# A change to a kernel

A Trainium2 kernel in raw Bass. Each change is traced through the code before it is run; then its result is given, and at the end why.

## The inputs

From the reference program:

~~~python
kernel_name = 'mk_flamingo_gated_d1_seqx_r8_3ce19a'
~~~

The reference program's inputs, by name, type and shape:

~~~text
x: float32 [64, 64, 128]
ctx_1024: float32 [64, 64, 128]
mask_Bx1xS2_if1: int32 [64, 1, 64]
g_xattn: float32 [1]
g_ffn: float32 [1]
L0_xattn_Wq: float32 [128, 128]
L0_xattn_bq: float32 [128]
L0_xattn_Wk: float32 [128, 128]
L0_xattn_bk: float32 [128]
L0_xattn_Wv: float32 [128, 128]
L0_xattn_bv: float32 [128]
L0_xattn_Wo: float32 [128, 128]
L0_xattn_bo: float32 [128]
L0_ffn_W1: float32 [8, 128, 512]
L0_ffn_b1: float32 [8, 512]
L0_ffn_W2: float32 [8, 512, 128]
L0_ffn_b2: float32 [8, 128]
L0_ffn_Wr: float32 [128, 8]
L0_ffn_br: float32 [8]
~~~

## The kernel

This version passes the check below. Parts that the changes do not touch are left out, as marked.

~~~python
import math
from contextlib import ExitStack
import numpy as np
import concourse.bass as bass
from concourse import mybir
F32 = mybir.dt.float32
F16 = mybir.dt.float16
I32 = mybir.dt.int32
ALU = mybir.AluOpType
ACT = mybir.ActivationFunctionType
AX = mybir.AxisListType
P = 128
B, S, D = 64, 64, 128
H, HD = 16, 8
T = B * S // P
NE, FF = 8, 512
FC = FF // P
NS = T + NE - 1
NA = 4
STK = 32
ROW_MAX, ROW_MASK = 24, 25
# ... lines 22 to 27 left out
RING = 4
C_ID, C_SEL, C_COS, C_SIN = 0, 128, 256, 512
C_IOTA, C_REV, C_TILE, C_PART, C_ONE, C_POW, C_EPS, NCF = 768, 896, 904, 936, 937, 953, 954, 955
K_ID, K_TRI, K_ONE, K_EXP, NCH = 0, 128, 256, 384, 384 + NE * P
def constants():
# ... lines 33 to 37 left out
    half = HD // 2
# ... lines 39 to 42 left out
    s = np.stack([-sin, sin], axis=-1).reshape(S, HD)
    f[:, C_COS:C_COS + 2 * D] = np.tile(c, (P // S, 2 * H))
    f[:, C_SIN:C_SIN + 2 * D] = np.tile(s, (P // S, 2 * H))
# ... lines 46 to 49 left out
    f[:, C_ONE:C_ONE + H] = 1
# ... lines 51 to 58 left out
        e[32 + i, i, :] = 1
    return f, h
def wait(eng, sem, n):
# ... lines 62 to 67 stand in the diff
    with stack:
        def sb(name, shape, dt=F32):
            return stack.enter_context(nc.sbuf_tensor(name, shape, dt))
        def sem(name):
            return stack.enter_context(nc.semaphore(name))
        cf = sb("cf", [P, NCF])
        ch = sb("ch", [P, NCH], F16)
        ident = cf[:, C_ID:C_ID + P]
        sel = cf[:, C_SEL:C_SEL + P]
        cos_t = cf[:, C_COS:C_COS + 2 * D]
        sin_t = cf[:, C_SIN:C_SIN + 2 * D]
        iota = cf[:, C_IOTA:C_IOTA + P]
        power = cf[:, C_POW:C_POW + 1]
        eps = cf[:, C_EPS:C_EPS + 1]
        ident_h = ch[:, K_ID:K_ID + P]
        tri_h = ch[:, K_TRI:K_TRI + P]
# ... lines 84 to 92 stand in the diff
        bv_bc = sb("bv_bc", [P, D])
        bo_col = sb("bo_col", [P, 1])
        c_tmp = sb("c_tmp", [P, D])
# ... lines 96 to 102 left out
        mask_f = sb("mask_f", [P, T])
        mask_b = sb("mask_b", [P, T])
        wr_f = sb("wr_f", [P, NE])
        wr_h = sb("wr_h", [P, 2, NE], F16)
        br_bc = sb("br_bc", [P, NE])
        w1_f = sb("w1_f", [P, 2, FF])
        w1_h = sb("w1_h", [P, NE, FF], F16)
        w1_l = sb("w1_l", [P, NE, FF], F16)
        w2_f = sb("w2_f", [P, NE, FC, D])
        b1_f = sb("b1_f", [P, FF])
        b1_h = sb("b1_h", [P, FF], F16)
        b2_f = sb("b2_f", [P, D])
        b2_h = sb("b2_h", [P, D], F16)
# ... lines 116 to 121 left out
        z = sb("z", [P, 2, D])
        zcT = sb("zcT", [P, 2, 2, D])
# ... lines 124 to 141 stand in the diff
        st6b = sb("st6b", [P, 2, 6])
        mvb = sb("mvb", [P, 2, 2])
        rstdb = sb("rstdb", [P, 2, 1])
        z2 = sb("z2", [P, 2, D])
        z2T = sb("z2T", [P, 2, 2, P], F16)
# ... lines 147 to 152 left out
        gate_h = sb("gate_h", [P, 2, T], F16)
# ... lines 154 to 157 left out
        oh = sb("oh", [P, T, NE], F16)
# ... lines 159 to 166 left out
        place = sb("place", [P, T, P], F16)
        pay = sb("pay", [P, T, 4, NS], F16)
        tile_h = sb("tile_h", [P, T], F16)
# ... lines 170 to 177 left out
        got_h = got[:, :, :].bitcast(F16)
        gT = sb("gT", [P, 2, 2, P], F16)
        hT = sb("hT", [P, 2, FC, P])
        fin = sb("fin", [P, RING, D])
        ps = [stack.enter_context(nc.psum_tensor(f"ps{i}", [P, 1024], F32)) for i in range(4)]
        bank = [ps[i // 2][:, 512 * (i % 2):512 * (i % 2) + 512] for i in range(8)]
        def f_ps_T(par):
            return bank[par][:, 0:P].bitcast(F16)
        ps_st = ps[0]
        ps_s = ps[1]
# ... lines 188 to 222 stand in the diff
        (f_idx, f_T, f_Tev, f_h, f_gelu, f_y, f_x2, f_fin, f_zero) = (sem(n) for n in (
            "ffn_index", "ffn_transposed", "ffn_copied", "ffn_hidden", "ffn_gelu", "ffn_y", "ffn_x2", "ffn_final",
            "ffn_zeroed"))
        f_got = [sem(f"ffn_gathered{i}") for i in range(RING)]
        f_st = [sem(f"ffn_scattered{i}") for i in range(RING)]
# ... lines 228 to 236 left out
        def tile_of(a, t):
            return a[:, bass.ds(t, 1), :].rearrange("p o n -> p (o n)")
        LAST_LAG = 7
        PRO = 8
        def pipeline(eng, step):
# ... lines 242 to 248 left out
        def stage(i, it, lag, u):
            looped = not isinstance(it, int)
            t0 = i - lag
            on_ = looped or 0 <= t0 < T
            rnd = u + t0 // RING if looped else t0 // RING
            return on_, it - lag, t0 % RING, t0 % 2, rnd
# ... lines 255 to 272 left out
        def _(sp):
            sp.dma_start(cf[:, :], const_f).then_inc(s_const, 16)
            sp.dma_start(x_all[:, 0:4, :], x_d[:, 0:4, :]).then_inc(s_x0, 16)
            sp.dma_start(ch[:, :], const_h).then_inc(s_const, 16)
            for n, w in enumerate((Wq, Wk, Wv, Wo)):
                sp.dma_start(w_nat[:, n, :], w).then_inc(s_wts, 16)
            sp.dma_start(mask_i[:, :], mask.rearrange("(t b) o s -> t (b o s)", b=2)).then_inc(s_wts, 16)
            sp.dma_start(bias_qk[:, 0:D], vec(bq).partition_broadcast(P)).then_inc(s_wts, 16)
            sp.dma_start(bias_qk[:, D:2 * D], vec(bk).partition_broadcast(P)).then_inc(s_wts, 16)
            sp.dma_start(bv_bc[:, :], vec(bv).partition_broadcast(P)).then_inc(s_wts, 16)
            sp.dma_start(bo_col[:, :], bo.rearrange("(p o) -> p o", o=1)).then_inc(s_wts, 16)
            sp.dma_start(gates[:, 0:1], vec(g_x).partition_broadcast(P)).then_inc(s_wts, 16)
            sp.dma_start(gates[:, 1:2], vec(g_f).partition_broadcast(P)).then_inc(s_wts, 16)
            sp.dma_start(wr_f[:, :], Wr).then_inc(s_wts, 16)
            sp.dma_start(br_bc[:, :], vec(br).partition_broadcast(P)).then_inc(s_wts, 16)
            sp.wait_ge(s_z0, 2)
            for r in (0, 32):
                sp.dma_start(b1_f[r:r + NE, :], b1).then_inc(s_bld, 16)
                sp.dma_start(b2_f[r:r + NE, :], b2).then_inc(s_bld, 16)
            sp.dma_start(x_all[:, 4:T, :], x_d[:, 4:T, :]).then_inc(s_x1, 16)
            def step(i, it, u):
# ... lines 294 to 311 stand in the diff
                    wait(sp, st_done, t - RING + 1)
                    for g in range(4):
                        r = slice(STK * g, STK * g + STK)
                        sp.dma_start(kbd[r, s, g // 2, :, g % 2, :],
                                     kT[r, par, :, :].rearrange("p a (b k) -> p (a b) k", b=2)).then_inc(kbd_ld[s], 16)
# ... lines 317 to 322 stand in the diff
            for s in range(RING):
                sp.wait_ge(row_st[s], 16 * T // RING)
        @block.gpsimd
        def _(pool):
            pool.memset(kbd[:, :, :, :, :, :], 0.0).then_inc(s_init, 1)
            pool.wait_ge(s_const, 32)
            pool.wait_ge(s_wts, 16 * 13)
            pool.tensor_tensor(bias_rot[:, :], bias_qk[:, :], cos_t, ALU.mult).then_inc(rope1, 1)
            pool.tensor_tensor(paired(bias_tmp[:, :]), swapped(bias_qk[:, :]), paired(sin_t), ALU.mult).then_inc(rope2, 1)
            pool.wait_ge(rope1, 1)
# ... lines 333 to 339 stand in the diff
                on_, t, s, par, rnd = stage(i, it, 0, u)
                if on_:
                    pool.wait_ge(bn_a, t + 1)
                    pool.tensor_tensor(rvar[:, par, 0:1], mv[:, par, 1:2], eps, ALU.add).then_inc(rv1, 1)
                    pool.wait_ge(rv1, t + 1)
                    pool.tensor_tensor(rstd[:, par, :], rvar[:, par, 0:1], power, ALU.pow).then_inc(rs1, 1)
                on_, t, s, par, rnd = stage(i, it, 5, u)
                if on_:
# ... lines 348 to 353 stand in the diff
                    wait(pool, hi_done, 2 * t - 2)
                    wait(pool, lo_done, 2 * t - 2)
                    pool.tensor_tensor(rot[:, par, :], qk[:, par, :], cos_t, ALU.mult).then_inc(rope1, 1)
                    pool.tensor_tensor(paired(rot_s[:, par, :]), swapped(qk[:, par, :]), paired(sin_t),
                                       ALU.mult).then_inc(rope2, 1)
                    pool.wait_ge(rope2, t + 2)
                    pool.tensor_tensor(rot[:, par, :], rot[:, par, :], rot_s[:, par, :], ALU.add).then_inc(rope3, 1)
                    pool.wait_ge(rope3, t + 2)
                    pool.tensor_tensor(rot[:, par, :], rot[:, par, :], bias_rot[:, :], ALU.add).then_inc(rope_done, 1)
                on_, t, s, par, rnd = stage(i, it, 5, u)
                if on_:
                    pool.wait_ge(bn2_a, t + 1)
                    pool.tensor_tensor(rvar[:, par, 1:2], mvb[:, par, 1:2], eps, ALU.add).then_inc(rv2, 1)
                    pool.wait_ge(rv2, t + 1)
                    pool.tensor_tensor(rstdb[:, par, :], rvar[:, par, 1:2], power, ALU.pow).then_inc(rs2, 1)
                on_, t, s, par, rnd = stage(i, it, 1, u)
                if on_:
# ... lines 371 to 379 stand in the diff
            for s in range(RING):
                pool.wait_ge(row_st[s], 16 * T // RING)
            def ffn(i, it, u):
                on_, t, s, par, rnd = fstage(i, it, 0, u)
                if on_:
# ... lines 385 to 390 stand in the diff
                        bounds_check=B * S - 1, oob_is_err=False).then_inc(f_got[s], 16)
# ... lines 392 to 397 stand in the diff
                        bounds_check=B * S - 1, oob_is_err=False).then_inc(f_st[s], 16)
            ffn_pipeline(pool, ffn)
            for s in range(RING):
                pool.wait_ge(f_st[s], 16 * len(range(s, NS, RING)))
        @block.scalar
# ... lines 403 to 417 stand in the diff
                if on_:
# ... lines 419 to 428 stand in the diff
                    act.wait_ge(s_w1ld[it % 2], 16 * (it // 2 + 1))
                    act.activation(w1_h[:, it, :], w1_f[:, it % 2, :], ACT.Copy, scale=W1_SCALE).then_inc(s_w1hi, 1)
                on_, t, s, par, rnd = stage(i, it, 1, u)
                if on_:
                    act.wait_ge(proj_done, t + 1)
                    wait(act, rope_done, t - 1)
                    act.activation(qk[:, par, :], ps_proj[:, 0:2 * D], ACT.Copy).then_inc(qk_ev, 1)
# ... lines 436 to 442 stand in the diff
                    wait(act, pv_done, t - RING + 1)
                    v_ps = ps_proj[:, 2 * D:3 * D].rearrange("p (j hh d) -> p j hh d", hh=2, d=HD)
                    for b in range(2):
                        for hh in range(2):
                            act.activation(vx[64 * hh:64 * hh + 64, s, b, :, 16 * hh:16 * hh + HD],
                                           v_ps[64 * b:64 * b + 64, :, hh, :], ACT.Copy).then_inc(v_ev, 1)
                on_, t, s, par, rnd = stage(i, it, 4, u)
                if on_:
                    act.wait_ge(st_done, t + 1)
# ... lines 452 to 457 stand in the diff
                    wait(act, lg_done, t - 1)
                    act.activation(z2T[:, par, :, :].rearrange("p a n -> p (a n)"), ps_z2, ACT.Copy).then_inc(z2T_ev, 1)
# ... lines 460 to 462 left out
            def ffn(i, it, u):
                on_, t, s, par, rnd = fstage(i, it, 2, u)
                if on_:
                    act.wait_ge(f_T, t + 1)
                    wait(act, f_h, t - 1)
                    act.activation(gT[:, par, :, :].rearrange("p a n -> p (a n)"), f_ps_T(par), ACT.Copy).then_inc(f_Tev, 1)
                on_, t, s, par, rnd = fstage(i, it, 3, u)
                if on_:
                    act.wait_ge(f_h, t + 1)
                    wait(act, f_y, t - 1)
                    act.activation(hT[:, par, :, :].rearrange("p c n -> p (c n)"), bank[2 + par], ACT.Gelu,
                                   scale=1.0 / W1_SCALE).then_inc(f_gelu, 1)
            ffn_pipeline(act, ffn)
        @block.tensor
# ... lines 477 to 493 stand in the diff
                    pe.wait_ge(z_rdy, t + 1)
                    pe.wait_ge(ctx_ld[s], rnd * 16 + 16)
                    wait(pe, zcT_ev, t)
                    wait(pe, z2T_ev, t - 5)
                    pe.transpose(ps_zc[:, 0:D], z[:, par, :], ident)
                    pe.transpose(ps_zc[:, D:2 * D], ctx_sb[:, s, :], ident).then_inc(zcT_done, 1)
                on_, t, s, par, rnd = stage(i, it, 4, u)
# ... lines 501 to 518 stand in the diff
                    pe.wait_ge(zcT_ev, t + 1)
                    wait(pe, v_ev, t * 4)
                    wait(pe, lg_ev, t - 6)
                    pe.matmul(ps_proj[:, 0:D], zcT[:, par, 0, :], wT[:, 0, :], start=True, stop=True)
                    pe.matmul(ps_proj[:, D:3 * D], zcT[:, par, 1, :], wT[:, 1:3, :].rearrange("p a n -> p (a n)"),
                              start=True, stop=True).then_inc(proj_done, 1)
                on_, t, s, par, rnd = stage(i, it, 5, u)
                if on_:
# ... lines 527 to 533 stand in the diff
                            c = (j // 4) * P + b * S
                            mm = pe.matmul(ps_o[r:r + 32, c:c + S], vx[:, s, b, j, :], pr[:, par, b, j, :],
                                           start=True, stop=True)
# ... lines 537 to 575 stand in the diff
                    wait(pe, z2T_ev, t)
                    pe.wait_ge(zcT_ev, t + 6 if not isinstance(t, int) else min(t + 6, T))
                    for n in range(2):
                        mm = pe.transpose(ps_z2[:, P * n:P * n + P], row_h[:, s, (2 + n) * D:(3 + n) * D], ident_h)
                    mm.then_inc(z2T_done, 1)
                on_, t, s, par, rnd = stage(i, it, 7, u)
                if on_:
                    pe.wait_ge(z2T_ev, t + 1)
                    pe.wait_ge(s_wrs, 2)
                    wait(pe, v_ev, t * 4 + 28 if not isinstance(t, int) else min(t * 4 + 28, 4 * T))
# ... lines 586 to 592 left out
            pe.matmul(bank[0][:, 0:T * NE], tri_h, ohf, start=True, stop=True)
            pe.matmul(bank[1][:, 0:T * NE], ones_h, ohf, start=True, stop=True).then_inc(r_pe, 1)
            pe.wait_ge(r_pay, 6)
            for t in range(T):
                mm = pe.matmul(bank[2][:, 0:4 * NS], place[:, t, :], pay[:, t, :, :].rearrange("p c n -> p (c n)"),
                               start=(t == 0), stop=(t == T - 1))
            mm.then_inc(r_pe, 1)
# ... lines 600 to 605 left out
            def ffn(i, it, u):
                on_, t, s, par, rnd = fstage(i, it, 2, u)
                if on_:
                    pe.wait_ge(f_got[s], rnd * 16 + 16)
                    wait(pe, f_Tev, t - 1)
                    for n in range(2):
                        mm = pe.transpose(f_ps_T(par)[:, P * n:P * n + P], got_h[:, s, (2 + n) * D:(3 + n) * D], ident_h)
                    mm.then_inc(f_T, 1)
                on_, t, s, par, rnd = fstage(i, it, 3, u)
                if on_:
# ... lines 616 to 618 left out
                    for c in range(FC):
                        o = bank[2 + par][:, P * c:P * c + P]
                        w_h = w1_h[:, bass.ds(e, 1), P * c:P * c + P].rearrange("p o n -> p (o n)")
                        w_l = w1_l[:, bass.ds(e, 1), P * c:P * c + P].rearrange("p o n -> p (o n)")
                        one = exp_h[:, bass.ds(e, 1), :].rearrange("p o n -> p (o n)")
# ... lines 624 to 626 left out
                        mm = pe.matmul(o, w_l, gT[:, par, 0, :], start=False, stop=True)
                    mm.then_inc(f_h, 1)
                on_, t, s, par, rnd = fstage(i, it, 4, u)
                if on_:
# ... lines 631 to 633 left out
                    o = bank[4 + par][:, 0:D]
                    one = exp_h[:, bass.ds(e, 1), :].rearrange("p o n -> p (o n)")
                    pe.matmul(o, one, b2_h[:, :], start=True, stop=False)
                    for c in range(FC):
                        mm = pe.matmul(o, hT[:, par, c, :], w2_f[:, bass.ds(e, 1), c, :].rearrange("p o n -> p (o n)"),
                                       start=False, stop=(c == FC - 1))
                    mm.then_inc(f_y, 1)
            ffn_pipeline(pe, ffn)
        @block.vector
# ... lines 643 to 660 stand in the diff
            dve.tensor_tensor(c_tmp[:, :], w_nat[:, 3, :], bv_bc[:, :], ALU.mult).then_inc(s_prep, 1)
            dve.wait_ge(s_prep, 1)
            dve.tensor_reduce(c_col[:, 0:1], c_tmp[:, :], AX.X, ALU.add).then_inc(s_prep, 1)
            dve.wait_ge(s_prep, 2)
            dve.wait_ge(s_tg, 1)
            dve.tensor_scalar(c_col[:, 1:2], c_col[:, 0:1], bo_col[:, :], tg[:, 0:1], ALU.add, ALU.mult).then_inc(s_prep, 1)
            dve.wait_ge(s_prep, 3)
            dve.tensor_scalar(c_bc[:, :], ones_h, c_col[:, 1:2], None, ALU.mult).then_inc(s_prep, 1)
            dve.tensor_copy(wr_h[:, 0, :], wr_f[:, :]).then_inc(s_wrs, 1)
            dve.wait_ge(s_wrs, 1)
            dve.tensor_tensor(wr_h[:, 1, :], wr_f[:, :], wr_h[:, 0, :], ALU.subtract).then_inc(s_wrs, 1)
            dve.wait_ge(s_bld, 64)
            dve.tensor_scalar(b1_h[:, :], b1_f[:, :], W1_SCALE, None, ALU.mult).then_inc(s_bh, 1)
            dve.tensor_copy(b2_h[:, :], b2_f[:, :]).then_inc(s_bh, 1)
            dve.wait_ge(s_bh, 2)
            lo = slice(32, 32 + NE)
# ... lines 677 to 683 stand in the diff
            def ring_wait(sems, t, u, back, per):
                i_, it_ = t
                looped = not isinstance(it_, int)
                t0 = i_ - back
                if looped or t0 >= 0:
                    n = (u + t0 // RING if looped else t0 // RING) + 1
                    dve.wait_ge(sems[t0 % RING], n * per)
            def step(i, it, u):
                on_, t, s, par, rnd = stage(i, it, 0, u)
                if on_:
                    if isinstance(it, int) and it == 4:
# ... lines 695 to 706 stand in the diff
                    ring_wait(kbd_ld, (i - 2, it), u, 2, 64)
                    dve.tensor_copy(kT[:, par, :, :].rearrange("p a n -> p (a n)"), ps_stk[:, NA * P:2 * NA * P]
                                    ).then_inc(k_ev, 1)
                on_, t, s, par, rnd = stage(i, it, 0, u)
                if on_:
                    dve.wait_ge(rs1, t + 1)
                    wait(dve, zcT_done, t - 1)
                    dve.tensor_scalar(z[:, par, :], tile_of(x_all, t), mv[:, par, 0:1], rstd[:, par, :],
                                      ALU.subtract, ALU.mult).then_inc(z_rdy, 1)
                if isinstance(it, int) and it < NE:
                    dve.wait_ge(s_w1hi, it + 1)
                    dve.scalar_tensor_tensor(out=w1_l[:, it, :], in0=w1_f[:, it % 2, :], scalar=W1_SCALE,
# ... lines 719 to 738 stand in the diff
                    dve.wait_ge(xg_done, t + 1)
                    wait(dve, row_st[s], rnd * 16)
                    wait(dve, z2T_done, t - RING + 1)
                    dve.scalar_tensor_tensor(out=row[:, s, 0:D], in0=ps_op, scalar=tg[:, 0:1], in1=xg[:, par, :],
                                             op0=ALU.mult, op1=ALU.add).then_inc(x2_done, 1)
# ... lines 744 to 776 stand in the diff
                    dve.tensor_tensor(tile_of(logit, t), ps_lg, br_bc[:, :], ALU.add).then_inc(lg_ev, 1)
            pipeline(dve, step)
# ... lines 779 to 783 left out
            def bc(a, n):
                return a.rearrange("p (t o) -> p t o", o=1).broadcast_to([P, T, n])
            def over_t(a, n):
                return a.rearrange("p (o n) -> p o n", o=1).broadcast_to([P, T, n])
# ... lines 788 to 791 left out
            dve.tensor_tensor(ldif[:, :, :], logit[:, :, :], bc(lmax[:, :], NE), ALU.subtract).then_inc(r_dif, 1)
            then(dve.tensor_tensor(eq[:, :, :], logit[:, :, :], bc(lmax[:, :], NE), ALU.is_equal))
            then(dve.tensor_tensor(cand[:, :, :], eq[:, :, :], over_t(cf[:, C_REV:C_REV + NE], NE), ALU.mult))
# ... lines 795 to 836 left out
            for c, v in ((1, tile_h[:, :]), (2, gate_h[:, 0, :]), (3, gate_h[:, 1, :])):
                dve.tensor_tensor(pay[:, :, c, :], pay[:, :, 0, :], bc(v, NS), ALU.mult).then_inc(r_pay, 1)
# ... lines 839 to 841 left out
            then(dve.tensor_tensor(te_c[:, :, :],
                                   cf[0:1, C_IOTA:C_IOTA + NS].rearrange("p (n o) -> p n o", o=1).broadcast_to([1, NS, NE - 1]),
                                   base[0:1, 1, 5:4 + NE].rearrange("p (o n) -> p o n", o=1).broadcast_to([1, NS, NE - 1]),
# ... lines 845 to 848 left out
            got_ps = bank[2][:, 0:4 * NS].rearrange("p (c n) -> p c n", c=4)
            then(dve.tensor_copy(idx[:, 0, :], got_ps[:, 0, :]))
            then(dve.tensor_scalar(idx[:, 1, :], idx[:, 0, :], 0.0, OUT_OF_RANGE, ALU.is_equal, ALU.mult))
            then(dve.scalar_tensor_tensor(out=idx[:, 2, :], in0=got_ps[:, 1, :], scalar=float(P), in1=idx[:, 1, :],
                                          op0=ALU.mult, op1=ALU.add))
# ... lines 854 to 857 left out
            then(dve.tensor_scalar(slot_gate[:, 0, :], slot_gate[:, 1, :], tg[:, 1:2], None, ALU.mult))
            dve.memset(got[:, :, :], 0.0).then_inc(f_zero, 1)
            dve.engine_nop().then_inc(r_tiles, 1)
            def ffn(i, it, u):
                on_, t, s, par, rnd = fstage(i, it, 0, u)
# ... lines 863 to 873 stand in the diff
                if on_:
                    dve.wait_ge(f_y, t + 1)
                    dve.wait_ge(f_x2, t + 1)
                    dve.scalar_tensor_tensor(out=fin[:, s, :], in0=bank[4 + par][:, 0:D],
                                             scalar=slot_gate[:, 0, bass.ds(t, 1)], in1=fin[:, s, :],
                                             op0=ALU.mult, op1=ALU.add).then_inc(f_fin, 1)
# ... lines 880 to 883 left out
def kernel(**inputs):
# ... lines 885 to 893 left out
    rows = nc.dram_tensor("rows", (B * S, ROW), F32, kind="Internal").ap()
# ... lines 895 to 898 left out
~~~

## The check

Each version is built for the chip and then run in the instruction-level simulator with its race detector on. The run must end, and the outputs must be finite and agree with the reference within bounds. A version can fail by a data race, a semaphore race, a deadlock, NaN or inf, wrong values, a read of memory that it has not written, or a refusal by the build. The simulator fills memory that was never written with NaN and refuses most reads of bytes that still belong to an earlier tile.

## Change 1, to the kernel above

~~~diff
--- before.py
+++ after.py
@@ -62,6 +62,8 @@
     if isinstance(n, int) and n <= 0:
         return
     eng.wait_ge(sem, n)
+def alone(eng, sem, n):
+    eng.wait_ge(sem, n)
 def build(nc, x, ctx_in, mask, g_x, g_f, Wq, bq, Wk, bk, Wv, bv, Wo, bo, W1, b1, W2, b2, Wr, br,
           const_f, const_h, rows, out):
     stack = ExitStack()
@@ -84,9 +86,7 @@
         ones_h = ch[:, K_ONE:K_ONE + P]
         exp_h = ch[:, K_EXP:].rearrange("p (e n) -> p e n", e=NE)
         w_nat = sb("w_nat", [P, 4, D])
-        wo_pad = sb("wo_pad", [P, H, 16])
-        wT = sb("wT", [P, 3, D])
-        woT = sb("woT", [P, 2, D])
+        wT = sb("wT", [P, 4, D])
         bias_qk = sb("bias_qk", [P, 2 * D])
         bias_rot = sb("bias_rot", [P, 2 * D])
         bias_tmp = sb("bias_tmp", [P, 2 * D])
@@ -124,18 +124,19 @@
         qk = sb("qk", [P, 2, 2 * D])
         rot = sb("rot", [P, 2, 2 * D])
         rot_s = sb("rot_s", [P, 2, 2 * D])
-        stk = sb("stk", [P, 2, 2, H, STK], F16)
+        stq = sb("stq", [P, RING, H, STK], F16)
+        stk = sb("stk", [P, 2, H, STK], F16)
         kT = sb("kT", [P, 2, NA, P], F16)
         qT = sb("qT", [P, RING, NA, P], F16)
+        q2T = sb("q2T", [P, 2, NA, P], F16)
         kbd = sb("kbd", [P, RING, 2, 2 * NA, 2, S], F16)
         vx = sb("vx", [P, RING, 2, 8, 32])
         mx = sb("mx", [P, 2, H])
-        nm = sb("nm", [P, 2, H], F16)
-        nmT = sb("nmT", [H, 2, P], F16)
         pr = sb("pr", [P, 2, 2, 8, S])
         oT = sb("oT", [P, 2, 2, P])
-        rden = sb("rden", [P, 2, 2, P])
-        on = sb("on", [P, 2, 2, P])
+        rden = sb("rden", [P, 2, H])
+        on = sb("on", [P, 2, D])
+        onT = sb("onT", [P, 2, P])
         xg = sb("xg", [P, 2, D])
         row = sb("row", [P, RING, ROW])
         row_h = row[:, :, :].bitcast(F16)
@@ -188,35 +189,35 @@
         ps_zc = bank[4][:, 0:2 * D]
         ps_z2 = bank[4][:, 256:384].bitcast(F16)
         ps_stk = bank[5].bitcast(F16)
-        ps_den = bank[5][:, 0:2 * P]
+        ps_oT = bank[5][:, 0:2 * P]
+        ps_onT = bank[5][:, 256:256 + P]
         ps_proj = bank[6][:, 0:3 * D]
         ps_lg = bank[6][:, 384:384 + NE]
-        ps_mT = bank[7][0:H, 0:64].bitcast(F16)
-        ps_o = bank[7][:, 64:64 + 2 * P]
-        ps_op = bank[7][:, 320:320 + D]
+        ps_q2 = bank[7][:, 0:2 * P].bitcast(F16)
+        ps_o = bank[7][:, 256:256 + 2 * P]
+        ps_op = bank[7][:, 0:D]
         s_const, s_wts, s_x0, s_x1, s_w1hi, s_w1lo, s_w2ld, s_bld = (sem(n) for n in (
             "const_loaded", "weights_loaded", "x_first_loaded", "x_loaded", "w1_hi_made", "w1_lo_made", "w2_loaded",
             "expert_biases_loaded"))
         s_w1ld = [sem(f"w1_loaded{i}") for i in range(2)]
         s_z0, s_wrs, s_bh, s_mb = sem("zeroed"), sem("router_split"), sem("expert_biases_split"), sem("mask_bias_made")
-        s_init, s_wop, s_mn, s_prep, s_setT, s_setE, s_tg = (sem(n) for n in (
-            "buffers_zeroed", "wo_padded", "mask_ready", "setup_steps", "setup_transposed", "setup_copied", "gates_ready"))
+        s_init, s_mn, s_prep, s_setT, s_setE, s_tg = (sem(n) for n in (
+            "buffers_zeroed", "mask_ready", "setup_steps", "setup_transposed", "setup_copied", "gates_ready"))
         ctx_ld = [sem(f"ctx_loaded{i}") for i in range(RING)]
         kbd_ld = [sem(f"kbd_loaded{i}") for i in range(RING)]
-        max_ld = [sem(f"max_loaded{i}") for i in range(RING)]
         row_st = [sem(f"row_stored{i}") for i in range(RING)]
         (bn_s, bn_a, rs1, z_rdy, zcT_done, zcT_ev, proj_done, qk_ev, v_ev, rope1, rope2, rope3, rope_done,
-         hi_done, lo_done, stk_done, k_ev, q_ev, s_done, mx_done, nm_done, mT_done, mT_ev, st_done, p_rdy,
-         pv_done, o_ev, den_done, rden_done, on_done, op_done, xg_done, x2_done, bn2_s, bn2_a, rs2, z2_done,
+         hi_done, lo_done, stk_done, k_ev, q_ev, s_done, mx_done, nm_done, q2_done, q2_ev, st_done, p_rdy,
+         pv_done, o_ev, oT_done, rden_done, on_done, onT_done, onT_ev, op_done, xg_done, x2_done, bn2_s, bn2_a, rs2, z2_done,
          zh_done, zl_done, z2T_done, z2T_ev, lg_done, lg_ev) = (sem(n) for n in (
              "stats", "mean_var", "rstd_made", "z_made", "zc_transposed", "zc_copied", "projected", "qk_copied",
              "v_copied", "rope_cos", "rope_sin", "rope_sum", "rope_made", "hi_made", "lo_made",
              "stacks_transposed", "k_copied", "q_copied", "scores_made", "max_made", "negmax_made",
-             "max_transposed", "max_copied", "scoresT_made", "probs_made", "pv_made", "o_copied",
-             "den_made", "rden_made", "o_normalised", "attn_projected", "xg_made", "x2_made", "stats2",
+             "q2_transposed", "q2_copied", "scoresT_made", "probs_made", "pv_made", "o_copied",
+             "o_transposed", "rden_made", "o_normalised", "on_transposed", "on_copied", "attn_projected", "xg_made", "x2_made", "stats2",
              "mean_var2", "rstd2_made", "z2_made", "z2_hi_made", "z2_lo_made", "z2_transposed", "z2_copied",
              "logits_made", "logits_copied"))
-        rv1, rv2 = sem("var_eps"), sem("var_eps2")
+        rv1, rv2, mrow = sem("var_eps"), sem("var_eps2"), sem("max_row_cleared")
         km_done, kb_done, f_io = sem("keys_masked"), sem("mask_rows_made"), sem("ffn_index_out")
         r_dif, r_oh, r_pay = sem("route_differences"), sem("route_onehot"), sem("route_payload")
         r_step, r_exp, r_pe, r_tiles = (sem(n) for n in ("route_step", "route_exp", "route_products", "route_tiles"))
@@ -294,18 +295,13 @@
                 on_, t, s, par, rnd = stage(i, it, 0, u)
                 if on_:
                     wait(sp, zcT_done, t - RING + 1)
+                    alone(sp, s_const, 16)
                     sp.dma_start(ctx_sb[:, s, :], ctx_d[bass.ds(t, 1), :, :].rearrange("o p d -> (o p) d")
                                  ).then_inc(ctx_ld[s], 16)
                 if isinstance(it, int) and it < NE:
                     wait(sp, s_w1lo, it - 1)
                     sp.dma_start(w1_f[:, it % 2, :], W1[it]).then_inc(s_w1ld[it % 2], 16)
                     sp.dma_start(w2_f[:, it, :, :], W2[it].rearrange("(c p) d -> p c d", p=P)).then_inc(s_w2ld, 16)
-                on_, t, s, par, rnd = stage(i, it, 4, u)
-                if on_:
-                    sp.wait_ge(mT_ev, t + 1)
-                    for a in range(NA):
-                        sp.dma_start(qT[ROW_MAX:P:STK, s, a, :], nmT[4 * a:4 * a + 4, par, :]
-                                     ).then_inc(max_ld[s], 16)
                 on_, t, s, par, rnd = stage(i, it, 2, u)
                 if on_:
                     sp.wait_ge(k_ev, t + 1)
@@ -317,6 +313,7 @@
                 on_, t, s, par, rnd = stage(i, it, 6, u)
                 if on_:
                     sp.wait_ge(zl_done, t + 1)
+                    alone(sp, s_const, 16)
                     sp.dma_start(rows_d[bass.ds(t, 1), :, :].rearrange("o p n -> (o p) n"), row[:, s, :]
                                  ).then_inc(row_st[s], 16)
             pipeline(sp, step)
@@ -333,7 +330,7 @@
             pool.wait_ge(rope2, 1)
             pool.tensor_tensor(bias_rot[:, :], bias_rot[:, :], bias_tmp[:, :], ALU.add).then_inc(rope3, 1)
             pool.wait_ge(rope3, 1)
-            pool.wait_ge(s_setE, 7)
+            pool.wait_ge(s_setE, 6)
             pool.wait_ge(s_x0, 16)
             pool.wait_ge(s_x1, 16)
             def step(i, it, u):
@@ -348,6 +345,9 @@
                     wait(pool, x2_done, t - 1)
                     pool.tensor_tensor(xg[:, par, :], tile_of(x_all, t), attn_c[:, :], ALU.add).then_inc(xg_done, 1)
                 on_, t, s, par, rnd = stage(i, it, 1, u)
+                if on_:
+                    wait(pool, q2_done, t - RING + 1)
+                    pool.memset(stq[:, s, :, ROW_MAX:ROW_MAX + 1], 0.0).then_inc(mrow, 1)
                 if on_:
                     pool.wait_ge(qk_ev, t + 1)
                     pool.wait_ge(rope1, t + 1)
@@ -371,9 +371,9 @@
                     pool.wait_ge(hi_done, 2 * t + 2)
                     q_f = rot[:, par, 0:D].rearrange("p (h d) -> p h d", d=HD)
                     k_f = rot[:, par, D:2 * D].rearrange("p (h d) -> p h d", d=HD)
-                    pool.tensor_tensor(stk[:, par, 0, :, 16:24], q_f, stk[:, par, 0, :, 0:8], ALU.subtract
+                    pool.tensor_tensor(stq[:, s, :, 16:24], q_f, stq[:, s, :, 0:8], ALU.subtract
                                        ).then_inc(lo_done, 1)
-                    pool.tensor_tensor(stk[:, par, 1, :, 8:16], k_f, stk[:, par, 1, :, 0:8], ALU.subtract
+                    pool.tensor_tensor(stk[:, par, :, 8:16], k_f, stk[:, par, :, 0:8], ALU.subtract
                                        ).then_inc(lo_done, 1)
             pipeline(pool, step)
             pool.wait_ge(f_zero, 1)
@@ -385,6 +385,7 @@
                     pool.wait_ge(f_idx, t + 1)
                     wait(pool, f_x2, t - RING + 1)
                     wait(pool, f_T, t - RING + 1)
+                    alone(pool, s_const, 32)
                     pool.indirect_dma_start(
                         out=got[:, s, :], out_offset=None, in_=rows,
                         in_offset=bass.IndirectOffsetOnAxis(ap=idx_s[:, s:s + 1], axis=0),
@@ -392,6 +393,7 @@
                 on_, t, s, par, rnd = fstage(i, it, 4, u)
                 if on_:
                     pool.wait_ge(f_fin, t + 1)
+                    alone(pool, s_const, 32)
                     pool.indirect_dma_start(
                         out=out_d, out_offset=bass.IndirectOffsetOnAxis(ap=idx_o[:, s:s + 1], axis=0),
                         in_=fin[:, s, :], in_offset=None,
@@ -403,15 +405,12 @@
         def _(act):
             act.wait_ge(s_wts, 16 * 13)
             act.activation(tg[:, :], gates[:, :], ACT.Tanh).then_inc(s_tg, 1)
-            for n in range(3):
+            for n in range(4):
                 act.wait_ge(s_setT, n + 1)
                 act.activation(wT[:, n, :], bank[n][:, 0:D], ACT.Copy).then_inc(s_setE, 1)
-            for n in range(2):
-                act.wait_ge(s_setT, n + 4)
-                act.activation(woT[:, n, :], bank[3 + n][:, 0:D], ACT.Copy).then_inc(s_setE, 1)
+            act.wait_ge(s_setT, 5)
+            act.activation(mask_f[:, :], bank[5][:, 0:T], ACT.Copy).then_inc(s_setE, 1)
             act.wait_ge(s_setT, 6)
-            act.activation(mask_f[:, :], bank[5][:, 0:T], ACT.Copy).then_inc(s_setE, 1)
-            act.wait_ge(s_setT, 7)
             act.activation(attn_c[:, :], bank[6][:, 0:D], ACT.Copy).then_inc(s_setE, 1)
             def step(i, it, u):
                 on_, t, s, par, rnd = stage(i, it, 1, u)
@@ -419,10 +418,15 @@
                     act.wait_ge(zcT_done, t + 1)
                     wait(act, proj_done, t - 1)
                     act.activation(zcT[:, par, :, :].rearrange("p a n -> p (a n)"), ps_zc, ACT.Copy).then_inc(zcT_ev, 1)
+                on_, t, s, par, rnd = stage(i, it, 4, u)
+                if on_:
+                    act.wait_ge(q2_done, t + 1)
+                    wait(act, st_done, t - 1)
+                    act.activation(q2T[:, par, :, :].rearrange("p a n -> p (a n)"), ps_q2, ACT.Copy).then_inc(q2_ev, 1)
                 on_, t, s, par, rnd = stage(i, it, 2, u)
                 if on_:
                     act.wait_ge(k_ev, t + 1)
-                    wait(act, st_done, t - RING + 1)
+                    wait(act, s_done, t - RING + 1)
                     act.activation(qT[:, s, :, :].rearrange("p a n -> p (a n)"), ps_stk[:, 0:NA * P], ACT.Copy
                                    ).then_inc(q_ev, 1)
                 if isinstance(it, int) and it < NE:
@@ -436,7 +440,7 @@
                 on_, t, s, par, rnd = stage(i, it, 5, u)
                 if on_:
                     act.wait_ge(pv_done, t + 1)
-                    wait(act, on_done, t - 1)
+                    wait(act, oT_done, t - 1)
                     act.activation(oT[:, par, :, :].rearrange("p a n -> p (a n)"), ps_o, ACT.Copy).then_inc(o_ev, 1)
                 on_, t, s, par, rnd = stage(i, it, 1, u)
                 if on_:
@@ -452,6 +456,11 @@
                     wait(act, pv_done, t - 1)
                     act.activation(pr[:, par, :, :, :].rearrange("p b j q -> p (b j q)"), ps_st[:, :], ACT.Exp,
                                    scale=SCALE).then_inc(p_rdy, 1)
+                on_, t, s, par, rnd = stage(i, it, 5, u)
+                if on_:
+                    act.wait_ge(onT_done, t + 1)
+                    wait(act, op_done, t - 1)
+                    act.activation(onT[:, par, :], ps_onT, ACT.Copy).then_inc(onT_ev, 1)
                 on_, t, s, par, rnd = stage(i, it, 6, u)
                 if on_:
                     act.wait_ge(z2T_done, t + 1)
@@ -477,17 +486,13 @@
         def _(pe):
             pe.wait_ge(s_const, 32)
             pe.wait_ge(s_wts, 16 * 13)
-            for n in range(3):
+            for n in range(4):
                 pe.transpose(bank[n][:, 0:D], w_nat[:, n, :], ident).then_inc(s_setT, 1)
-            pe.wait_ge(s_wop, 2)
-            for n in range(2):
-                pe.transpose(bank[3 + n][:, 0:D], wo_pad[:, 8 * n:8 * n + 8, :].rearrange("p h c -> p (h c)"), ident
-                             ).then_inc(s_setT, 1)
             pe.wait_ge(s_mn, 2)
             pe.transpose(bank[5][:, 0:T], mask_n[:, :], cf[0:T, C_ID:C_ID + T]).then_inc(s_setT, 1)
             pe.wait_ge(s_prep, 4)
             pe.matmul(bank[6][:, 0:D], c_bc[:, :], ident, start=True, stop=True).then_inc(s_setT, 1)
-            pe.wait_ge(s_setE, 7)
+            pe.wait_ge(s_setE, 6)
             def step(i, it, u):
                 on_, t, s, par, rnd = stage(i, it, 1, u)
                 if on_:
@@ -501,18 +506,23 @@
                 if on_:
                     pe.wait_ge(nm_done, t + 1)
                     wait(pe, x2_done, t - 1)
-                    pe.transpose(ps_mT, nm[:, par, :], ident_h).then_inc(mT_done, 1)
+                    for a in range(NA):
+                        mm = pe.transpose(ps_q2[:, P * a:P * a + P],
+                                          stq[:, s, 4 * a:4 * a + 4, :].rearrange("p h r -> p (h r)"), ident_h)
+                    mm.then_inc(q2_done, 1)
                 on_, t, s, par, rnd = stage(i, it, 2, u)
                 if on_:
                     pe.wait_ge(lo_done, 2 * t + 2)
                     pe.wait_ge(hi_done, 2 * t + 2)
-                    wait(pe, rden_done, t - 3)
+                    wait(pe, onT_ev, t - 3)
+                    pe.wait_ge(mrow, t + 1)
                     wait(pe, q_ev, t)
                     for w in range(2):
                         for a in range(NA):
                             c = (w * NA + a) * P
+                            src = stk[:, par, :, :] if w else stq[:, s, :, :]
                             mm = pe.transpose(ps_stk[:, c:c + P],
-                                              stk[:, par, w, 4 * a:4 * a + 4, :].rearrange("p h r -> p (h r)"), ident_h)
+                                              src[:, 4 * a:4 * a + 4, :].rearrange("p h r -> p (h r)"), ident_h)
                     mm.then_inc(stk_done, 1)
                 on_, t, s, par, rnd = stage(i, it, 1, u)
                 if on_:
@@ -527,7 +537,7 @@
                     pe.wait_ge(p_rdy, t + 1)
                     pe.wait_ge(v_ev, t * 4 + 4)
                     wait(pe, x2_done, t)
-                    wait(pe, mT_ev, t + 2 if not isinstance(t, int) else min(t + 2, T))
+                    wait(pe, q2_ev, t + 2 if not isinstance(t, int) else min(t + 2, T))
                     for b in range(2):
                         for j in range(8):
                             r = 32 * (j % 4)
@@ -537,39 +547,50 @@
                     mm.then_inc(pv_done, 1)
                 on_, t, s, par, rnd = stage(i, it, 4, u)
                 if on_:
-                    pe.wait_ge(max_ld[s], rnd * 64 + 64)
+                    pe.wait_ge(q2_ev, t + 1)
                     wait(pe, p_rdy, t)
                     for b in range(2):
                         for j in range(8):
                             mm = pe.matmul(ps_st[:, 512 * b + S * j:512 * b + S * j + S],
                                            kbd[:, s, j % 2, 2 * (j // 2) + b, :, :].rearrange("p h k -> p (h k)"),
-                                           qT[:, s, j // 2, S * b:S * b + S], start=True, stop=True)
+                                           q2T[:, par, j // 2, S * b:S * b + S], start=True, stop=True)
                     mm.then_inc(st_done, 1)
                 on_, t, s, par, rnd = stage(i, it, 5, u)
                 if on_:
                     pe.wait_ge(o_ev, t + 1)
-                    wait(pe, rden_done, t)
+                    wait(pe, onT_ev, t)
                     wait(pe, q_ev, t + 4 if not isinstance(t, int) else min(t + 4, T))
                     for n in range(2):
-                        mm = pe.matmul(ps_den[:, P * n:P * n + P], sel, oT[:, par, n, :], start=True, stop=True)
-                    mm.then_inc(den_done, 1)
-                on_, t, s, par, rnd = stage(i, it, 3, u)
-                if on_:
-                    pe.wait_ge(kbd_ld[s], rnd * 64 + 64)
-                    pe.wait_ge(q_ev, t + 1)
-                    wait(pe, mx_done, t)
-                    for j in range(8):
+                        mm = pe.transpose(ps_oT[:, P * n:P * n + P], oT[:, par, n, :], ident)
+                    mm.then_inc(oT_done, 1)
+                def scores(t, s, par, rnd, half):
+                    if half == 0:
+                        pe.wait_ge(kbd_ld[s], rnd * 64 + 64)
+                        pe.wait_ge(q_ev, t + 1)
+                        wait(pe, mx_done, t)
+                    for j in range(4 * half, 4 * half + 4):
                         for b in range(2):
                             mm = pe.matmul(ps_s[S * b:S * b + S, P * j:P * j + P], qT[:, s, j // 2, S * b:S * b + S],
-                                           kbd[:, s, j % 2, 2 * (j // 2) + b, :, :].rearrange("p h k -> p (h k)"), start=True, stop=True)
-                    mm.then_inc(s_done, 1)
+                                           kbd[:, s, j % 2, 2 * (j // 2) + b, :, :].rearrange("p h k -> p (h k)"),
+                                           start=True, stop=True)
+                    if half == 1:
+                        mm.then_inc(s_done, 1)
+                on_, t, s, par, rnd = stage(i, it, 3, u)
+                if on_:
+                    scores(t, s, par, rnd, 0)
                 on_, t, s, par, rnd = stage(i, it, 5, u)
                 if on_:
                     pe.wait_ge(on_done, t + 1)
+                    pe.transpose(ps_onT, on[:, par, :], ident).then_inc(onT_done, 1)
+                on_, t, s, par, rnd = stage(i, it, 3, u)
+                if on_:
+                    scores(t, s, par, rnd, 1)
+                on_, t, s, par, rnd = stage(i, it, 5, u)
+                if on_:
+                    pe.wait_ge(onT_ev, t + 1)
+                    pe.wait_ge(q2_ev, t + 2 if not isinstance(t, int) else min(t + 2, T))
                     pe.wait_ge(o_ev, t + 1)
-                    for n in range(2):
-                        mm = pe.matmul(ps_op, on[:, par, n, :], woT[:, n, :], start=(n == 0), stop=(n == 1))
-                    mm.then_inc(op_done, 1)
+                    pe.matmul(ps_op, onT[:, par, :], wT[:, 3, :], start=True, stop=True).then_inc(op_done, 1)
                 on_, t, s, par, rnd = stage(i, it, 6, u)
                 if on_:
                     pe.wait_ge(zl_done, t + 1)
@@ -643,18 +664,16 @@
         def _(dve):
             dve.memset(b1_f[:, :], 0.0).then_inc(s_z0, 1)
             dve.memset(b2_f[:, :], 0.0).then_inc(s_z0, 1)
-            dve.memset(stk[:, :, :, :, :], 0.0).then_inc(s_z0, 1)
+            dve.memset(stk[:, :, :, :], 0.0).then_inc(s_z0, 1)
+            dve.memset(stq[:, :, :, :], 0.0).then_inc(s_z0, 1)
             dve.memset(vx[:, :, :, :, :], 0.0).then_inc(s_z0, 1)
-            dve.memset(wo_pad[:, :, :], 0.0).then_inc(s_wop, 1)
-            dve.wait_ge(s_z0, 4)
-            dve.memset(stk[:, :, 0, :, ROW_MASK:ROW_MASK + 1], 1.0).then_inc(s_z0, 1)
-            dve.memset(stk[:, :, 1, :, ROW_MAX:ROW_MAX + 1], 1.0).then_inc(s_z0, 1)
+            dve.wait_ge(s_z0, 5)
+            dve.memset(stq[:, :, :, ROW_MASK:ROW_MASK + 1], 1.0).then_inc(s_z0, 1)
+            dve.memset(stk[:, :, :, ROW_MAX:ROW_MAX + 1], 1.0).then_inc(s_z0, 1)
             for hh in range(2):
                 dve.memset(vx[64 * hh:64 * hh + 64, :, :, :, 16 * hh + HD:16 * hh + HD + 1], 1.0).then_inc(s_z0, 1)
             dve.wait_ge(s_wts, 16 * 13)
             dve.wait_ge(s_const, 32)
-            dve.wait_ge(s_wop, 1)
-            dve.tensor_copy(wo_pad[:, :, 0:HD], w_nat[:, 3, :].rearrange("p (h d) -> p h d", d=HD)).then_inc(s_wop, 1)
             dve.tensor_copy(mask_n[:, :], mask_i[:, :]).then_inc(s_mn, 1)
             dve.wait_ge(s_mn, 1)
             dve.tensor_scalar(mask_n[:, :], mask_n[:, :], 0.0, None, ALU.not_equal).then_inc(s_mn, 1)
@@ -677,7 +696,7 @@
             dve.scalar_tensor_tensor(out=b1_h[lo, :], in0=b1_f[lo, :], scalar=W1_SCALE, in1=b1_h[lo, :],
                                      op0=ALU.mult, op1=ALU.subtract).then_inc(s_bh, 1)
             dve.tensor_tensor(b2_h[lo, :], b2_f[lo, :], b2_h[lo, :], ALU.subtract).then_inc(s_bh, 1)
-            dve.wait_ge(s_setE, 6)
+            dve.wait_ge(s_setE, 5)
             dve.tensor_scalar(mask_b[:, :], mask_f[:, :], 1.0, -MASKED, ALU.subtract, ALU.mult).then_inc(s_mb, 1)
             dve.wait_ge(s_mb, 1)
             dve.wait_ge(s_x0, 16)
@@ -695,12 +714,19 @@
                         dve.wait_ge(s_x1, 16)
                     dve.bn_stats(st6[:, par, :], tile_of(x_all, t)).then_inc(bn_s, 1)
                     dve.wait_ge(bn_s, t + 1)
+                    alone(dve, s_const, 32)
                     dve.bn_aggr(mv[:, par, :], st6[:, par, :]).then_inc(bn_a, 1)
-                on_, t, s, par, rnd = stage(i, it, 4, u)
-                if on_:
-                    dve.wait_ge(mT_done, t + 1)
-                    ring_wait(max_ld, (i - 4, it), u, 2, 64)
-                    dve.tensor_copy(nmT[:, par, :], ps_mT).then_inc(mT_ev, 1)
+                on_, t, s, par, rnd = stage(i, it, 6, u)
+                if on_:
+                    dve.wait_ge(rs2, t + 1)
+                    wait(dve, zl_done, t - 1)
+                    dve.tensor_scalar(z2[:, par, :], row[:, s, 0:D], mvb[:, par, 0:1], rstdb[:, par, :],
+                                      ALU.subtract, ALU.mult).then_inc(z2_done, 1)
+                    dve.wait_ge(z2_done, t + 1)
+                    dve.tensor_copy(row_h[:, s, 2 * D:3 * D], z2[:, par, :]).then_inc(zh_done, 1)
+                    dve.wait_ge(zh_done, t + 1)
+                    dve.tensor_tensor(row_h[:, s, 3 * D:4 * D], z2[:, par, :], row_h[:, s, 2 * D:3 * D], ALU.subtract
+                                      ).then_inc(zl_done, 1)
                 on_, t, s, par, rnd = stage(i, it, 2, u)
                 if on_:
                     dve.wait_ge(stk_done, t + 1)
@@ -719,20 +745,39 @@
                                              in1=w1_h[:, it, :], op0=ALU.mult, op1=ALU.subtract).then_inc(s_w1lo, 1)
                 on_, t, s, par, rnd = stage(i, it, 5, u)
                 if on_:
-                    dve.wait_ge(den_done, t + 1)
+                    dve.wait_ge(oT_done, t + 1)
                     wait(dve, on_done, t - 1)
-                    dve.reciprocal(rden[:, par, :, :].rearrange("p a n -> p (a n)"), ps_den).then_inc(rden_done, 1)
+                    o_ps = ps_oT.rearrange("p (h c) -> p h c", c=16)
+                    dve.reciprocal(rden[:, par, :], o_ps[:, :, HD]).then_inc(rden_done, 1)
                     dve.wait_ge(rden_done, t + 1)
-                    wait(dve, op_done, t - 1)
-                    dve.tensor_tensor(on[:, par, :, :], oT[:, par, :, :], rden[:, par, :, :], ALU.mult).then_inc(on_done, 1)
+                    wait(dve, onT_done, t - 1)
+                    dve.tensor_tensor(on[:, par, :].rearrange("p (h d) -> p h d", d=HD), o_ps[:, :, 0:HD],
+                                      rden[:, par, :].rearrange("p (h o) -> p h o", o=1).broadcast_to([P, H, HD]),
+                                      ALU.mult).then_inc(on_done, 1)
+                on_, t, s, par, rnd = stage(i, it, 1, u)
+                if on_:
+                    dve.wait_ge(rope_done, t + 1)
+                    wait(dve, stk_done, t - 1)
+                    wait(dve, q2_done, t - RING + 1)
+                    q_f = rot[:, par, 0:D].rearrange("p (h o d) -> p h o d", d=HD, o=1)
+                    k_f = rot[:, par, D:2 * D]
+                    dve.tensor_scalar(k_f, k_f, mask_f[:, bass.ds(t, 1)], None, ALU.mult).then_inc(km_done, 1)
+                    dve.tensor_copy(stq[:, s, :, 0:16].rearrange("p h (c d) -> p h c d", c=2),
+                                    q_f.broadcast_to([P, H, 2, HD])).then_inc(hi_done, 1)
+                    dve.tensor_scalar(stk[:, par, :, ROW_MASK], cf[:, C_ONE:C_ONE + H], mask_b[:, bass.ds(t, 1)],
+                                      None, ALU.mult).then_inc(kb_done, 1)
+                    dve.wait_ge(km_done, t + 1)
+                    k_hi = stk[:, par, :, 0:32].rearrange("p h (c d) -> p h c d", c=2)[:, :, :, 0:HD]
+                    dve.tensor_copy(k_hi, k_f.rearrange("p (h o d) -> p h o d", d=HD, o=1).broadcast_to([P, H, 2, HD])
+                                    ).then_inc(hi_done, 1)
                 on_, t, s, par, rnd = stage(i, it, 3, u)
                 if on_:
                     dve.wait_ge(s_done, t + 1)
                     dve.tensor_reduce(mx[:, par, :], ps_s[:, :].rearrange("p (h k) -> p h k", k=S), AX.X, ALU.max
                                       ).then_inc(mx_done, 1)
                     dve.wait_ge(mx_done, t + 1)
-                    wait(dve, mT_done, t - 1)
-                    dve.tensor_scalar(nm[:, par, :], mx[:, par, :], -1.0, None, ALU.mult).then_inc(nm_done, 1)
+                    dve.wait_ge(stk_done, t + 1)
+                    dve.tensor_scalar(stq[:, s, :, ROW_MAX], mx[:, par, :], -1.0, None, ALU.mult).then_inc(nm_done, 1)
                 on_, t, s, par, rnd = stage(i, it, 5, u)
                 if on_:
                     dve.wait_ge(op_done, t + 1)
@@ -744,33 +789,8 @@
                     dve.wait_ge(x2_done, t + 1)
                     dve.bn_stats(st6b[:, par, :], row[:, s, 0:D]).then_inc(bn2_s, 1)
                     dve.wait_ge(bn2_s, t + 1)
+                    alone(dve, s_const, 32)
                     dve.bn_aggr(mvb[:, par, :], st6b[:, par, :]).then_inc(bn2_a, 1)
-                on_, t, s, par, rnd = stage(i, it, 1, u)
-                if on_:
-                    dve.wait_ge(rope_done, t + 1)
-                    wait(dve, stk_done, t - 1)
-                    q_f = rot[:, par, 0:D].rearrange("p (h o d) -> p h o d", d=HD, o=1)
-                    k_f = rot[:, par, D:2 * D]
-                    dve.tensor_scalar(k_f, k_f, mask_f[:, bass.ds(t, 1)], None, ALU.mult).then_inc(km_done, 1)
-                    dve.tensor_copy(stk[:, par, 0, :, 0:16].rearrange("p h (c d) -> p h c d", c=2),
-                                    q_f.broadcast_to([P, H, 2, HD])).then_inc(hi_done, 1)
-                    dve.tensor_scalar(stk[:, par, 1, :, ROW_MASK], cf[:, C_ONE:C_ONE + H], mask_b[:, bass.ds(t, 1)],
-                                      None, ALU.mult).then_inc(kb_done, 1)
-                    dve.wait_ge(km_done, t + 1)
-                    k_hi = stk[:, par, 1, :, 0:32].rearrange("p h (c d) -> p h c d", c=2)[:, :, :, 0:HD]
-                    dve.tensor_copy(k_hi, k_f.rearrange("p (h o d) -> p h o d", d=HD, o=1).broadcast_to([P, H, 2, HD])
-                                    ).then_inc(hi_done, 1)
-                on_, t, s, par, rnd = stage(i, it, 5, u)
-                if on_:
-                    dve.wait_ge(rs2, t + 1)
-                    wait(dve, zl_done, t - 1)
-                    dve.tensor_scalar(z2[:, par, :], row[:, s, 0:D], mvb[:, par, 0:1], rstdb[:, par, :],
-                                      ALU.subtract, ALU.mult).then_inc(z2_done, 1)
-                    dve.wait_ge(z2_done, t + 1)
-                    dve.tensor_copy(row_h[:, s, 2 * D:3 * D], z2[:, par, :]).then_inc(zh_done, 1)
-                    dve.wait_ge(zh_done, t + 1)
-                    dve.tensor_tensor(row_h[:, s, 3 * D:4 * D], z2[:, par, :], row_h[:, s, 2 * D:3 * D], ALU.subtract
-                                      ).then_inc(zl_done, 1)
                 on_, t, s, par, rnd = stage(i, it, 7, u)
                 if on_:
                     dve.wait_ge(lg_done, t + 1)
@@ -863,11 +883,13 @@
                 if on_:
                     if s != s or not isinstance(it, int) or it >= RING:
                         dve.wait_ge(f_got[s], rnd * 16)
+                    alone(dve, s_const, 32)
                     dve.tensor_copy(idx_s[:, s:s + 1], idx[:, 3, bass.ds(t, 1)]).then_inc(f_idx, 1)
                 on_, t, s, par, rnd = fstage(i, it, 2, u)
                 if on_:
                     dve.wait_ge(f_got[s], rnd * 16 + 16)
                     wait(dve, f_st[s], rnd * 16)
+                    alone(dve, s_const, 32)
                     dve.tensor_copy(idx_o[:, s:s + 1], idx[:, 3, bass.ds(t, 1)]).then_inc(f_io, 1)
                     dve.tensor_copy(fin[:, s, :], got[:, s, 0:D]).then_inc(f_x2, 1)
                 on_, t, s, par, rnd = fstage(i, it, 4, u)
~~~

### Trace

1. Hunks in order.
- A helper `alone` is added: one unconditional `wait_ge`.
- `wo_pad` and `woT` go, and `wT` becomes [P,4,D].
- `stk` splits into `stq` (RING slots) and `stk` (2 slots, K only). `q2T` and `onT` arrive, `nm` and `nmT` go, `rden` and `on` are reshaped.
- Bank 5 now holds `ps_stk`, `ps_oT` and `ps_onT`. Bank 7 holds `ps_q2`, `ps_o` and `ps_op`.
- `s_wop`, `max_ld`, `mT_*` and `den_done` go; `q2_*`, `oT_done`, `onT_*` and `mrow` arrive.
- SP drops the max DMA and gains two `alone(sp, s_const, 16)`.
- Pool gains the row-24 memset, writes `lo` into `stq`/`stk`, and gains two waits at 32.
- ACT setup is renumbered, with copies of q2T and onT added.
- PE gets four weight transposes, q2 transposes, an output transpose, scores in halves, and one output matmul.
- DVE memsets change, z2 moves to lag 6, normalisation moves to the token layout, and five waits at 32 are added.

2. Setup counts. PE increments `s_setT` four times for the weights, then for the mask (5) and for attn_c (6). ACT waits 1..4, 5, 6 and increments `s_setE` six times. Pool and PE wait 6; DVE waits 5 before reading `mask_f`, the fifth copy. These agree. The five `s_z0` memsets match `wait_ge(s_z0, 5)`. SP's wait at 2 is met by the first two of an in-order engine. No printed wait on `s_wop` or `max_ld` remains.

3. Layout of the output. Head 2j+hh, column c lands in `ps_o` at partition 32*(j%4)+16*hh+c, column block j//4. After two transposes `ps_oT` column 128*(j//4)+32*(j%4)+16*hh+c equals 16*head+c, which is the view `"p (h c)"` with c=16. Column HD holds the denominator from the ones in `vx`. `on` is [token, 8h+d], its transpose is [8h+d, token], and `wT[:,3,:]` is Wo transposed, so the product has the wanted shape. The tensor_tensor has one PSUM input, which the Trainium skill's PSUM page allows for the Vector engine.

4. Are `stq` slots reused too early? At step i=9, tile 8 (lag 1) uses slot 0. Pool's memset waits `q2_done` ≥ 5, so tile 4's second transpose is over. DVE's hi copy waits the same count, and Pool's lo write waits hi_done. The negmax of tile 6 goes to slot 2 after `wait_ge(stk_done, 7)`, so its zeroed row was already transposed. PE orders the memset by `pe.wait_ge(mrow, t + 1)`. At the start, the full `stq` memset precedes Pool's through DVE's s_z0 wait, s_mn, PE and s_setE. The two-slot `stk` is held by `wait(dve, stk_done, t - 1)`.

5. Bank 7 at step 9: q2 of tile 5 is written after `x2_done` ≥ 4, so x2 of tile 3 has been read. The PV of tile 4 waits q2_ev ≥ 6, so ACT has left the bank. The output matmul of tile 4 waits o_ev ≥ 5 and q2_ev ≥ 6. DVE's read of it then blocks the next step's q2 through x2_done. No two engines meet in this bank.

6. Bank 5 at step 9: stacks of tile 7 wait onT_ev ≥ 4, hence tile 3's onT copy, which follows its on_done. The oT transposes of tile 4 wait q_ev ≥ 8, and ACT's qT copy itself waited k_ev. The onT transpose waits on_done ≥ 5. All overlaps in the bank are ordered.

7. Could the reordering deadlock? In step 9, PE: zc of 8, q2 of 5, stacks of 7, proj of 8, PV of 4, scoresT of 5, oT of 4, half the scores of 6, onT of 4, the other half, op of 4. ACT: zcT, q2T, qT, qk, oT, vx, exp, onT. DVE: z2 of 3, kT of 7, z of 9, on of 4, hi of 8, max of 6, x2 of 4. Each wait points to an item earlier in that order: on needs oT, onT needs on, max needs the second half, x2 needs op. Pool's rs2 of 4 needs bn2_a, after DVE's hi, which needs Pool's earlier rope. z2 of 3 needs rs2 from step 8. At the ends, PE's `min(t + 2, T)` caps the count at the last tile. No cycle appears in the printed lines.

8. Other reuse: `mvb` of tile i-5 is written by DVE after z2 of i-6, and rs2 waits that bn2_a, so rstdb is not overwritten early. `q2T` is held by st_done, `oT` by oT_done, `onT` by op_done, `on` by onT_done. `qT` is now read only by the scores, and s_done holds it. SBUF shrinks overall.

9. The added waits. The ones at 32 on DVE and Pool equal the full total of `s_const`. On SP, what can meet `alone(sp, s_const, 16)`? SP issued `sp.dma_start(cf[:, :], const_f).then_inc(s_const, 16)` and `sp.dma_start(ch[:, :], const_h).then_inc(s_const, 16)` with no wait between them. Total 32, so 16 is a partial count with two DMAs outstanding.

10. Is anything before it on SP forcing 32? Its printed setup wait is `sp.wait_ge(s_z0, 2)`, met by two DVE memsets that depend on no DMA. At step 0, `wait(sp, zcT_done, -3)` returns without waiting. So the first `alone` runs at step 0 with both constant loads possibly in flight. The Trainium skill's DMA page says completion is not FIFO per issuing engine and that two DMAs in flight sharing one semaphore can let a wait pass on a mixture of their increments. The count 16 may come from cf, from ch, or from parts of both.

11. Does data hang on it? The ctx load that follows reads neither cf nor ch, so values stay right. The defect is the wait itself, met by different unordered increments. The other printed DMA semaphores are either per slot or waited at their full total; this wait departs from that. The lag-6 `alone` comes after zl_done, which chains back to s_const 32, so that one is harmless.

12. Weighing. Dataflow, banks, counts and layouts close in the printed lines. The remaining fault is SP's partial wait on `s_const` in its first step, present on every schedule as an ambiguity between two in-flight DMAs. A semaphore race is forecast; the doubt is whether the detector orders two loads of one queue.

Verdict before the run: it fails with a semaphore race (chance of passing: 30 in 100).

### Result

The version failed with a semaphore race.

~~~text
SemaphoreRace: SP (I-75) waits for semaphore $100 const_loaded >= 16, which can be met by SP (I-52) (incremented it to 16) and also by SP (I-54) (incremented it to 32): on hardware the wait may pass after either.
~~~

## Trying a fix

Steps 9 and 10 found it: SP (I-75) is the first `alone(sp, s_const, 16)`, and I-52 and I-54 are the `cf` and `ch` loads. The repair waits for their total, 32; the lag-6 twin carries the same partial count and is mended too.

~~~diff
--- before.py
+++ after.py
@@ -296,5 +296,5 @@
                 if on_:
                     wait(sp, zcT_done, t - RING + 1)
-                    alone(sp, s_const, 16)
+                    alone(sp, s_const, 32)
                     sp.dma_start(ctx_sb[:, s, :], ctx_d[bass.ds(t, 1), :, :].rearrange("o p d -> (o p) d")
                                  ).then_inc(ctx_ld[s], 16)
@@ -314,5 +314,5 @@
                 if on_:
                     sp.wait_ge(zl_done, t + 1)
-                    alone(sp, s_const, 16)
+                    alone(sp, s_const, 32)
                     sp.dma_start(rows_d[bass.ds(t, 1), :, :].rearrange("o p n -> (o p) n"), row[:, s, :]
                                  ).then_inc(row_st[s], 16)
~~~

At 32 the wait needs both constant loads in full, so neither alone can meet it. Both were issued earlier by SP and depend on nothing later, so no deadlock arises, and no count elsewhere moves. The remaining risk is a second fault in the reordered pipeline that the early race hid; the banks and slot reuse closed in the printed lines, so a pass is likelier. Chance of passing: 77 in 100.

The patched version passed the check.

The run confirms that the total of 32 closes the race and that no second fault shows in the simulator; the patched version was not run on a chip. The patch cures the fault, but gives up an overlap: the first context load, and SP's issues behind it, now wait for both constant loads, although that context load reads neither `cf` nor `ch`. The lag-6 edit was not tested alone and is not proven necessary.

## Why change 1 failed

The deciding rule: of two DMAs in flight on one semaphore, the increment that a wait does not count is safe only if it is ordered after that wait, or after the increments that the wait counted. Two loads in flight from one queue give neither order, as the Trainium skill's DMA page says of completion. Before the change SP had no such wait, so nothing there needed an order. On a chip an early pass would give the same values, since the context load uses neither constant.

The trace in hindsight. The forecast was right, and steps 9 and 10 decided it. Step 11 rightly adds that no data depends on the wait. Two side claims are false, and neither bears on the verdict. Step 1 counts five added DVE waits at 32, where the diff shows four. Step 8 says that SBUF shrinks, but the printed buffers grow by 64 bytes per partition: 5632 bytes are added and 5568 removed. Step 12's doubt, whether the detector orders two loads of one queue, is settled for their increments on one semaphore: it does not. The lag-6 wait called harmless in step 11 is not named by the message; the patched version changes it too. The order in step 7 and the reuse in step 8 rest partly on left-out lines; the patched version leaves both as they were, and its pass supports them as a whole without proving each claim.

To carry over. When a wait is added on a semaphore that several unordered DMAs increment, compare its count with the total of all increments that may be outstanding there; a partial count can be met by any of them, even where no data depends on it.
